# A change to a kernel

A Trainium2 kernel in raw Bass. Each change is traced through the code before it is run; then its result is given, and at the end why.

## The inputs

From the reference program:

~~~python
kernel_name = 'mk_flamingo_gated_d2_seqx_r8_f4dd32'
~~~

The reference program's inputs, by name, type and shape:

~~~text
x: float32 [4, 512, 128]
ctx_1024: float32 [4, 154, 128]
mask_BxSxS2_ik1: int32 [4, 512, 154]
g_xattn: float32 [2]
g_ffn: float32 [2]
L0_xattn_Wq: float32 [16, 128, 8]
L0_xattn_Wk: float32 [16, 128, 8]
L0_xattn_Wv: float32 [16, 128, 8]
L0_xattn_Wu: float32 [128, 128]
L0_xattn_bu: float32 [128]
L0_ffn_Wg: float32 [128, 8]
L0_ffn_W1: float32 [8, 128, 256]
L0_ffn_W2: float32 [8, 256, 128]
L1_xattn_Wq: float32 [128, 128]
L1_xattn_bq: float32 [128]
L1_xattn_Wk: float32 [128, 128]
L1_xattn_bk: float32 [128]
L1_xattn_Wv: float32 [128, 128]
L1_xattn_bv: float32 [128]
L1_xattn_Wr: float32 [128, 128]
L1_xattn_br: float32 [128]
L1_ffn_kernel: bfloat16 [128, 128]
L1_ffn_input_scale: float32 [1]
L1_ffn_kernel_scale: float32 [1]
L1_ffn_bias: bfloat16 [128]
~~~

## The kernel

This version passes the check below. Parts that the changes do not touch are left out, as marked.

~~~python
from contextlib import ExitStack
import concourse.bass as bass
from concourse import mybir
P = 128
ALU = mybir.AluOpType
ACT = mybir.ActivationFunctionType
X = mybir.AxisListType.X
F32 = mybir.dt.float32
BF16 = mybir.dt.bfloat16
F16 = mybir.dt.float16
I32 = mybir.dt.int32
U32 = mybir.dt.uint32
H, DK = 16, 8
HG = 4
NG = H // HG
ROWS = P // HG
MROW = 3 * DK
E_N, F_N = 8, 256
FC = E_N * F_N // P
WS = 64.0
MASKED = -1.0e30
EPS = 1e-5
TWO_PI = 6.283185307179586
TWO_PI_HI = 6.28125
TWO_PI_LO = TWO_PI - TWO_PI_HI
PI = 3.1415925
ROUND = 12582912.0
W_COLS = {}
# ... lines 29 to 34 left out
W_TOTAL = _at
W_EARLY = W_COLS["wg"][0]
C_COLS = {"ident": (0, 128), "lo_q": (128, 129), "lo_k": (129, 130), "one": (130, 131), "iota": (131, 139)}
C_TOTAL = 139
def flamingo_gated(nc, x, ctx_t, mask, wts, w1, w2, kern, kbias, consts, out):
    B, S, D = x.shape
    T = ctx_t.shape[2]
    ST = S // P
    T0 = P
    TR = T - T0
    TH = T // 2
# ... lines 46 to 49 left out
    with ExitStack() as stack:
        def sb(name, shape, dt):
            return stack.enter_context(nc.sbuf_tensor(name, shape, dt))
        def sem(name):
            return stack.enter_context(nc.semaphore(name))
# ... lines 55 to 85 left out
        def w(name):
            a, b = W_COLS[name]
            return w_sb[:, a:b]
        def cst(name):
            a, b = C_COLS[name]
            return c_sb[:, a:b]
# ... lines 92 to 102 left out
        bias_t = sb("bias_t", [P, 2, S], BF16)
# ... lines 104 to 114 left out
        xn0_t = sb("xn0_t", [P, S], F32)
# ... lines 116 to 138 left out
        comb_t = sb("comb_t", [P, S], F16)
# ... lines 140 to 153 left out
        fv = sb("fv", [P, ST * D], F32)
        fe = sb("fe", [P, ST * D], I32)
        fc = sb("fc", [P, ST * D], F32)
        fw = sb("fw", [P, ST * D], F32)
        fq = sb("fq", [P, ST * D], F32)
        fo = sb("fo", [P, ST * D], F32)
        fn = sb("fn", [P, ST * D], F32)
        xq = sb("xq", [P, ST, D], BF16)
        xq_t = sb("xq_t", [P, S], BF16)
        y_s = sb("y_s", [P, ST, D], BF16)
        y_sb = sb("y_sb", [P, ST, D], BF16)
        x4 = sb("x4", [P, ST, D], F32)
        ps = stack.enter_context(nc.psum_tensor("ps", [P, 8, 512], F32))
        def bank(n):
            return ps[:, n, :]
        def bank16(n, dt):
            return ps[:, n, :].bitcast(dt)
        ROWB, SCB, AVB, TRB, BA, BB = (0, 1), (2, 3), 4, 5, 6, 7
        def halves(b):
            return ps[:, b:b + 2, :].rearrange("p a (b t) -> p (a b) t", b=2)[:, :, 0:T]
        k_ps, s1_ps = halves(ROWB[0]), halves(BA)
        consts_in, early_in, late_in, ctx_all_in, w1_in, w2_in, kern_in = map(
            sem, ["consts_in", "early_in", "late_in", "ctx_all_in", "w1_in", "w2_in", "kern_in"])
        zeros_set, ones_set, gates_set, kc_mm, kc_ready, z_mm, z_reduced, khat_ready = map(
            sem, ["zeros_set", "ones_set", "gates_set", "kc_mm", "kc_ready", "z_mm", "z_reduced", "khat_ready"])
        attn_w_set, ffn_w_set, dve_setup, v1_mm, v1_ready = map(
            sem, ["attn_w_set", "ffn_w_set", "dve_setup", "v1_mm", "v1_ready"])
        x_loaded, x_res_loaded, ctx_loaded, mask_loaded, stored = map(
            sem, ["x_loaded", "x_res_loaded", "ctx_loaded", "mask_loaded", "stored"])
        dve_step, pool_step = sem("dve_step"), sem("pool_step")
        DVE_START, DVE_LOOP = 16, 32
        POOL_START, POOL_LOOP = 2, 4
        PER = {
            "ctx_rem_ready": 1, "mask_zero": 1, "bias_ready": 1, "bias_tr": 1, "bias_t_ready": 1,
            "k_mm": 1, "k_hi_ready": 1, "k_ready": 1, "v_mm": 1, "v_ready": 1,
            "var0_ready": 1, "rstd0_ready": 1, "xn0_ready": 1, "xn0_tr": 1, "xn0_t_ready": 1,
            "q_mm": NG, "q_hi_ready": NG, "q_ready": NG,
            "max_mm": 2 * NG * ST, "max_done": 2 * NG * ST, "max_tr": NG, "q_shifted": NG,
# ... lines 192 to 195 left out
            "gate_mm": 1, "gate_read": 1, "gap_ready": 1, "e_gap_ready": 1, "comb_ready": 1, "comb_tr": 1,
            "comb_t_ready": 1, "cbc_mm": E_N, "cbc_ready": E_N, "up_mm": FC, "h_ready": FC, "hc_ready": FC,
            "down_mm": FC, "ffn_t_ready": 1, "ffn_tr": 1, "x2_ready": 1,
            "var2_ready": 1, "rstd2_ready": 1, "xn2_ready": 1, "xn2_tr": 1, "xn2_t_ready": 1, "q1_mm": 1,
# ... lines 200 to 204 left out
        SEM = {name: sem(name) for name in PER}
        def at(name, b, k=None):
            return b * PER[name] + (PER[name] if k is None else k)
        rows = [("row_scores", ST * g + s) for g in range(NG) for s in range(ST)]
        for g in reversed(range(NG)):
            rows.insert(ST * g + ST + (1 if g < NG - 1 else 0), ("max_rows", g))
        prep = [("context", 0), ("bias", 0), ("norm_a", 0), ("k_blocks", 0), ("norm_b", 0), ("v_blocks", 0),
                ("bias_t", 0), ("xn0_t", 0), ("queries", 0), ("queries", 1), ("queries", 2), ("queries", 3)]
        def score_steps(g):
            return [("scores", (HG + 1) * g + j) for j in range(HG + 1)]
        attn = (score_steps(0) + score_steps(1) + [("weighted_v", 0), ("av_copy", 0)]
                + score_steps(2) + [("values_back", 0), ("weighted_v", 1), ("av_copy", 1)]
                + score_steps(3) + [("values_back", 1), ("weighted_v", 2), ("av_copy", 2), ("values_back", 2),
                                    ("weighted_v", 3), ("av_copy", 3), ("values_back", 3), ("project", 0)])
        gate = [("norm_a", 1), ("norm_b", 1), ("xn1_t", 0), ("gate", 0), ("top2", 0), ("combine", 0),
                ("comb_t", 0)] + [("spread", e) for e in range(E_N)]
        ffn = [("up", 0)] + [("ffn", f) for f in range(FC)]
        tail = [("ffn_out", 0), ("norm_a", 2), ("norm_b", 2), ("xn2_t", 0), ("q1", 0), ("s1", 0), ("p1_t", 0),
                ("o1", 0), ("norm_a", 3), ("norm_b", 3), ("quantize", 0), ("xq_t", 0), ("y1", 0)]
        BACK = gate + ffn + tail
        def merged(a, b):
            out, n = [], 0
            for k, step in enumerate(a):
                out.append(step)
                while n < len(b) and (n + 1) * len(a) <= (k + 1) * len(b):
                    out.append(b[n])
                    n += 1
            return out + b[n:]
        early_rows, late_rows = rows[:len(rows) // 2], rows[len(rows) // 2:]
        ALL = merged(gate, early_rows) + merged(ffn, late_rows) + merged(attn + prep, tail)
        prep_names, attn_names = {step for step in prep}, {step for step in rows + attn}
        def run(steps, order, b):
            for name, k in order:
                ahead = 2 if (name, k) in prep_names else 1 if (name, k) in attn_names else 0
                if name in steps and not (isinstance(b, int) and b + ahead >= B):
                    steps[name](b + ahead, k)
        def alone(eng):
            eng.wait_ge(consts_in, 16)
        block = stack.enter_context(nc.Block())
        @block.sync
        def _(sp):
            sp.dma_start(x_in[:, :, :], x_v[0, :, :, :]).then_inc(x_loaded, 16)
            sp.dma_start(w_sb[:, 0:W_EARLY], wts[:, 0:W_EARLY]).then_inc(early_in, 16)
            sp.dma_start(ctx_sb[:, :], ctx_t[0, :, :]).then_inc(ctx_loaded, 16)
            sp.dma_start(c_sb[:, :], consts[:, :]).then_inc(consts_in, 16)
            sp.dma_start(mask_sb[:, :, :], mask_v[0, :, :, :]).then_inc(mask_loaded, 16)
            sp.dma_start(w_sb[:, W_EARLY:W_TOTAL], wts[:, W_EARLY:W_TOTAL]).then_inc(late_in, 16)
            sp.dma_start(ctx_all[:, :, :], ctx_t.rearrange("b d t -> d b t")).then_inc(ctx_all_in, 16)
            sp.dma_start(w1_sb[:, :], w1[:, :]).then_inc(w1_in, 16)
            sp.dma_start(kern_sb[:, :], kern[:, :]).then_inc(kern_in, 16)
            sp.dma_start(kbias_sb[:, :], kbias[:, :]).then_inc(kern_in, 16)
            sp.dma_start(x_res[:, :, :], x_v[0, :, :, :]).then_inc(x_res_loaded, 16)
            sp.dma_start(w2_sb[:, :, :], w2.rearrange("p (c d) -> p c d", d=D)).then_inc(w2_in, 16)
            sp.sem_inc(stored, 1)
            def one(b):
                return b if isinstance(b, int) else bass.ds(b, 1)
            def tokens(v, b):
                return v[b, :, :, :] if isinstance(b, int) else v[bass.ds(b, 1), :, :, :].rearrange(
                    "a p s d -> (a p) s d")
            def load_next(b):
                sp.wait_ge(SEM["v_mm"], at("v_mm", b - 1))
                sp.dma_start(ctx_sb[:, :], ctx_t[b, :, :] if isinstance(b, int) else
                             ctx_t[bass.ds(b, 1), :, :].rearrange("a d t -> (a d) t")).then_inc(ctx_loaded, 16)
                sp.wait_ge(SEM["mask_zero"], at("mask_zero", b - 1))
                sp.dma_start(mask_sb[:, :, :], tokens(mask_v, b)).then_inc(mask_loaded, 16)
                sp.wait_ge(SEM["xn0_ready"], at("xn0_ready", b - 1))
                sp.dma_start(x_in[:, :, :], tokens(x_v, b)).then_inc(x_loaded, 16)
            def load_residual(b):
                sp.wait_ge(SEM["x1_ready"], at("x1_ready", b - 1))
                sp.dma_start(x_res[:, :, :], tokens(x_v, b)).then_inc(x_res_loaded, 16)
            def store(b):
                sp.wait_ge(SEM["x4_ready"], at("x4_ready", b))
                sp.dma_start(tokens(out_v, b), x4[:, :, :]).then_inc(stored, 16)
            load_next(1)
            load_residual(1)
            with sp.Fori(0, B - 2) as i:
                load_next(i + 2)
                store(i)
                load_residual(i + 2)
            store(B - 2)
            store(B - 1)
            sp.wait_ge(stored, 16 * B + 1)
        @block.gpsimd
        def _(pool):
            for t in (wq_rep, wk_rep, ctx_rem, kdiag, krem, neg_max, vaug, vrem, comb):
                nc.gpsimd.memset(t[:], 0.0).then_inc(zeros_set, 1)
            nc.gpsimd.memset(bias_rem[:], MASKED).then_inc(zeros_set, 1)
            nc.gpsimd.memset(half_neg[:], -0.5).then_inc(zeros_set, 1)
            nc.gpsimd.memset(eps[:], EPS).then_inc(zeros_set, 1)
            pool.wait_ge(zeros_set, 12)
            nc.gpsimd.memset(vaug[:, :, DK:DK + 1], 1.0).then_inc(ones_set, 1)
            for j in range(HG):
                pool.wait_ge(ones_set, j + 1)
                nc.gpsimd.memset(vrem[ROWS * j:ROWS * j + ROWS, :, j, DK:DK + 1], 1.0).then_inc(ones_set, 1)
            chain = [0, 0]
            def norm_a(b, n):
                pool.wait_ge(SEM[f"var{n}_ready"], at(f"var{n}_ready", b))
                chain[1] += 1
                nc.gpsimd.tensor_tensor(var_e[:, n, :], mv[:, n, :, 1], eps[:, :], ALU.add).then_inc(pool_step, 1)
                pool.wait_ge(pool_step, chain[0] + chain[1])
                nc.gpsimd.tensor_tensor(rstd[:, n, :], var_e[:, n, :], half_neg[:, :], ALU.pow
                                        ).then_inc(SEM[f"rstd{n}_ready"], 1)
            steps = {"norm_a": norm_a}
            run(steps, prep, -2)
            run(steps, prep, -1)
            assert chain[1] == POOL_START
            with pool.Fori(0, B - 2) as i:
                chain[:] = [POOL_START + i * POOL_LOOP, 0]
                run(steps, ALL, i)
            assert chain[1] == POOL_LOOP
            chain[:] = [POOL_START + (B - 2) * POOL_LOOP, 0]
            run(steps, ALL, B - 2)
            run(steps, BACK, B - 1)
        @block.scalar
        def _(act):
            def context_features():
                act.wait_ge(late_in, 16)
                act.wait_ge(kc_mm, 1)
                nc.scalar.activation(kz[:, :, :].rearrange("p (h b) t -> p h (b t)", h=2),
                                     ps[:, BA:BB + 1, 0:2 * T], ACT.Identity, bias=w("bk1")).then_inc(kc_ready, 1)
            def cosines():
                act.wait_ge(z_reduced, 1)
                nc.scalar.activation(khat[:, :, :], kz_n[:, :, :], ACT.Sin).then_inc(khat_ready, 1)
            def context(b, _):
                act.wait_ge(SEM["k_mm"], at("k_mm", b))
                nc.scalar.activation(k_hi[:, :, :], k_ps, ACT.Identity, bias=cst("one")
                                     ).then_inc(SEM["k_hi_ready"], 1)
            def copy_bias(b, _):
                act.wait_ge(SEM["bias_tr"], at("bias_tr", b))
                nc.scalar.activation(bias_t[:, :, :].rearrange("p a s -> p (a s)"), bank16(TRB, BF16), ACT.Copy
                                     ).then_inc(SEM["bias_t_ready"], 1)
            def copy_xn0(b, _):
                act.wait_ge(SEM["xn0_tr"], at("xn0_tr", b))
                nc.scalar.activation(xn0_t[:, :], bank(TRB), ACT.Copy).then_inc(SEM["xn0_t_ready"], 1)
            def queries(b, g):
                act.wait_ge(SEM["q_mm"], at("q_mm", b, g + 1))
                if g >= 2:
                    act.wait_ge(SEM["q_ready"], at("q_ready", b, g - 1))
                nc.scalar.activation(q_hi[:, g % 2, :], bank(SCB[g % 2]), ACT.Copy
                                     ).then_inc(SEM["q_hi_ready"], 1)
            def scores(b, n):
                g, j = divmod(n, HG + 1)
                act.wait_ge(SEM["score_mm"], at("score_mm", b, n + 1))
                if g >= 2 and j == 0:
                    act.wait_ge(SEM["av_mm"], at("av_mm", b, g - 1))
                nc.scalar.activation(probs_t[:, g % 2, j, :], bank(SCB[n % 2]), ACT.Exp
                                     ).then_inc(SEM["probs_ready"], 1)
            def av_copy(b, g):
                act.wait_ge(SEM["av_mm"], at("av_mm", b, g + 1))
                if g >= 2:
                    act.wait_ge(SEM["av_tr"], at("av_tr", b, g - 1))
                nc.scalar.activation(av_t[:, g % 2, :], bank(AVB), ACT.Copy).then_inc(SEM["av_ready"], 1)
            def project(b, _):
                act.wait_ge(SEM["att_tr"], at("att_tr", b))
                nc.scalar.activation(att_t[:, :], bank(TRB), ACT.Copy).then_inc(SEM["att_t_ready"], 1)
            def copy_xn1(b, _):
                act.wait_ge(SEM["xn1_tr"], at("xn1_tr", b))
                nc.scalar.activation(xn_hi[:, :], bank(BA), ACT.Copy).then_inc(SEM["xhi_ready"], 1)
            def top2(b, _):
                act.wait_ge(SEM["gap_ready"], at("gap_ready", b))
                nc.scalar.activation(e_gap[:, :], gap[:, :], ACT.Exp, scale=1.0 / WS
                                     ).then_inc(SEM["e_gap_ready"], 1)
            def comb_turn(b, _):
                act.wait_ge(SEM["comb_tr"], at("comb_tr", b))
                nc.scalar.activation(comb_t[:, :], bank16(BA, F16)[:, 0:S], ACT.Copy
                                     ).then_inc(SEM["comb_t_ready"], 1)
            def spread(b, e):
                act.wait_ge(SEM["cbc_mm"], at("cbc_mm", b, e + 1))
                nc.scalar.activation(cbc[:, e, :], bank((BB, BA)[e % 2]), ACT.Copy).then_inc(SEM["cbc_ready"], 1)
            def silu(b, f):
                act.wait_ge(SEM["up_mm"], at("up_mm", b, f + 1))
                if f >= 3:
                    act.wait_ge(SEM["hc_ready"], at("hc_ready", b, f - 2))
                nc.scalar.activation(h_sb[:, f % 3, :], bank(BA), ACT.Silu, scale=1.0 / WS
                                     ).then_inc(SEM["h_ready"], 1)
            def ffn_step(b, f):
                if f + 1 < FC:
                    silu(b, f + 1)
            def ffn_out(b, _):
                act.wait_ge(SEM["down_mm"], at("down_mm", b))
                nc.scalar.activation(ffn_t[:, :], bank(BB), ACT.Copy).then_inc(SEM["ffn_t_ready"], 1)
            def copy_xn2(b, _):
                act.wait_ge(SEM["xn2_tr"], at("xn2_tr", b))
                nc.scalar.activation(xn_t[:, :], bank(BB), ACT.Copy).then_inc(SEM["xn2_t_ready"], 1)
            def q1(b, _):
                act.wait_ge(SEM["q1_mm"], at("q1_mm", b))
                nc.scalar.activation(q1_t[:, :], bank(BA), ACT.Identity, bias=w("bq1")
                                     ).then_inc(SEM["q1_ready"], 1)
            def s1(b, _):
                act.wait_ge(SEM["nmax1_ready"], at("nmax1_ready", b))
                for s in range(ST):
                    nc.scalar.activation(p1[:, s, :], s1_ps[:, s, :], ACT.Exp, bias=nmax1[:, s:s + 1],
                                         accum_out=sum1[:, s:s + 1]).then_inc(SEM["p1_ready"], 1)
            def copy_p1(b, _):
                act.wait_ge(SEM["p1_tr"], at("p1_tr", b))
                nc.scalar.activation(p1_t[0:TH, 0, :], ps[0:TH, BA, :], ACT.Copy).then_inc(SEM["p1a_ready"], 1)
            def copy_xq(b, _):
                act.wait_ge(SEM["xq_tr"], at("xq_tr", b))
                nc.scalar.activation(xq_t[:, :], bank16(BB, BF16)[:, 0:S], ACT.Copy
                                     ).then_inc(SEM["xq_t_ready"], 1)
            def y1(b, _):
                act.wait_ge(SEM["y1_mm"], at("y1_mm", b))
                nc.scalar.activation(y_s[:, :, :].rearrange("p s d -> p (s d)"), bank(BA), ACT.Copy,
                                     scale=s_prod[:, 0:1]).then_inc(SEM["y1_ready"], 1)
            steps = {
                "context": context, "bias_t": copy_bias, "xn0_t": copy_xn0, "queries": queries, "scores": scores,
                "av_copy": av_copy, "project": project, "xn1_t": copy_xn1, "top2": top2, "comb_t": comb_turn,
                "spread": spread, "up": silu, "ffn": ffn_step, "ffn_out": ffn_out, "xn2_t": copy_xn2, "q1": q1,
                "s1": s1, "p1_t": copy_p1, "xq_t": copy_xq, "y1": y1,
            }
            act.wait_ge(early_in, 16)
            nc.scalar.activation(gates[:, :], w("g"), ACT.Tanh).then_inc(gates_set, 1)
            act.wait_ge(consts_in, 16)
            run(steps, prep, -2)
            context_features()
            cosines()
            run(steps, rows + attn, -1)
            run(steps, prep, -1)
            with act.Fori(0, B - 2) as i:
                run(steps, ALL, i)
            run(steps, ALL, B - 2)
            run(steps, BACK, B - 1)
        @block.vector
        def _(dve):
            setup = [0]
            def set_up(ins):
                setup[0] += 1
                ins.then_inc(dve_setup, 1)
                dve.wait_ge(dve_setup, setup[0])
            def round_e4m3(step, v, n, dst):
                step(nc.vector.tensor_scalar(fe[:, 0:n], v.bitcast(I32), 0x7F800000, None, ALU.bitwise_and))
                step(nc.vector.tensor_scalar(fc[:, 0:n], fe[:, 0:n].bitcast(F32), 2.0 ** -6, 1.5 * 2.0 ** 20,
                                             ALU.max, ALU.mult))
                step(nc.vector.tensor_tensor(fw[:, 0:n], v, fc[:, 0:n], ALU.add))
                step(nc.vector.tensor_tensor(fq[:, 0:n], fw[:, 0:n], fc[:, 0:n], ALU.subtract))
                step(nc.vector.tensor_tensor(fo[:, 0:n], fq[:, 0:n], fq[:, 0:n], ALU.mult))
                step(nc.vector.tensor_scalar(fn[:, 0:n], fo[:, 0:n], 448.0 ** 2, 3.0e38, ALU.is_gt, ALU.mult))
                step(nc.vector.tensor_scalar(fo[:, 0:n], fn[:, 0:n], 3.0e38, 0.0, ALU.mult, ALU.mult))
                return nc.vector.tensor_tensor(dst, fo[:, 0:n], fq[:, 0:n], ALU.add)
            scale = float(DK) ** -0.25
            dve.wait_ge(early_in, 16)
            dve.wait_ge(zeros_set, 12)
            for dst, src in ((wk_rep, "wk0"), (wq_rep, "wq0")):
                for r in range(3):
                    nc.vector.tensor_scalar(dst[:, :, DK * r:DK * r + DK],
                                            w(src).rearrange("p (h k) -> p h k", k=DK), scale, None, ALU.mult)
            dve.wait_ge(consts_in, 16)
            nc.vector.tensor_copy(ident16[:, :], ident)
            nc.vector.tensor_copy(identb[:, :], ident).then_inc(attn_w_set, 1)
            nc.vector.tensor_tensor(sel[:, :, :],
                                    ident[:, 0:E_N].unsqueeze(2).broadcast_to([P, E_N, P]),
                                    ident[:, E_N:2 * E_N].unsqueeze(2).broadcast_to([P, E_N, P]), ALU.add)
            dve.wait_ge(ones_set, HG + 1)
            def cosine_arguments():
                dve.wait_ge(late_in, 16)
                dve.wait_ge(z_mm, 1)
                zf = kz[:, :, :].rearrange("p b t -> p (b t)")
                rf = kz_n[:, :, :].rearrange("p b t -> p (b t)")
                nf = kz_k[:, :, :].rearrange("p b t -> p (b t)")
                set_up(nc.vector.tensor_scalar(kz[:, :, :].rearrange("p (h b) t -> p h (b t)", h=2),
                                               ps[:, BA:BB + 1, 0:2 * T], w("br1"), None, ALU.add))
                set_up(nc.vector.tensor_scalar(zf, zf, TWO_PI / 4, None, ALU.add))
                set_up(nc.vector.tensor_scalar(nf, zf, 1.0 / TWO_PI, ROUND, ALU.mult, ALU.add))
                set_up(nc.vector.tensor_scalar(nf, nf, ROUND, None, ALU.subtract))
                set_up(nc.vector.scalar_tensor_tensor(out=rf, in0=nf, scalar=-TWO_PI_HI, in1=zf,
                                                      op0=ALU.mult, op1=ALU.add))
                set_up(nc.vector.scalar_tensor_tensor(out=zf, in0=nf, scalar=-TWO_PI_LO, in1=rf,
                                                      op0=ALU.mult, op1=ALU.add))
                nc.vector.tensor_scalar(rf, zf, PI, -PI, ALU.min, ALU.max).then_inc(z_reduced, 1)
            def second_values():
                dve.wait_ge(v1_mm, 1)
                nc.vector.tensor_tensor(
                    v1[0:TH, :, :, :].rearrange("p b c d -> p (b c) d"),
                    ps[0:TH, BA:BB + 1, :].rearrange("p a (c d) -> p (a c) d", d=D),
                    w("bv1")[0:TH, :].unsqueeze(1).broadcast_to([TH, 2 * B, D]), ALU.add).then_inc(v1_ready, 1)
            def ffn_weights():
                set_up(nc.vector.tensor_scalar(wg_s[:, :], w("wg"), WS, None, ALU.mult))
                set_up(nc.vector.tensor_copy(wg_hi[:, :], wg_s[:, :]))
                nc.vector.tensor_tensor(wg_lo[:, :], wg_s[:, :], wg_hi[:, :], ALU.subtract)
                dve.wait_ge(w1_in, 16)
                w1_hf = w1_hi[:, :, :].rearrange("p c f -> p (c f)")
                w1_lf = w1_lo[:, :, :].rearrange("p c f -> p (c f)")
                set_up(nc.vector.tensor_scalar(w1_s[:, :], w1_sb[:, :], WS, None, ALU.mult))
                set_up(nc.vector.tensor_copy(w1_hf, w1_s[:, :]))
                nc.vector.tensor_tensor(w1_lf, w1_s[:, :], w1_hf, ALU.subtract).then_inc(ffn_w_set, 1)
                set_up(nc.vector.reciprocal(s_inv[:, :], w("s")))
                nc.vector.tensor_tensor(s_prod[:, :], w("s")[:, 0:1], w("s")[:, 1:2], ALU.mult)
                dve.wait_ge(kern_in, 32)
                set_up(nc.vector.tensor_scalar(fv[:, 0:P], kern_sb[:, :], s_inv[:, 1:2], None, ALU.mult))
                set_up(round_e4m3(set_up, fv[:, 0:P], P, kern_q[:, :]))
                dve.wait_ge(gates_set, 1)
            chain = [0, 0]
            def settled(ins):
                chain[1] += 1
                ins.then_inc(dve_step, 1)
                dve.wait_ge(dve_step, chain[0] + chain[1])
            def norm_source(n):
                return (x_in, x1, x2, x3)[n]
            def norm_a(b, n):
                if n == 0:
                    dve.wait_ge(x_loaded, b * 16 + 16)
# ... lines 506 to 514 left out
                last.then_inc(SEM[f"var{n}_ready"], 1)
            def norm_b(b, n):
                dve.wait_ge(SEM[f"rstd{n}_ready"], at(f"rstd{n}_ready", b))
                by = rstd[:, n, :]
                if n == 0:
                    settled(nc.vector.tensor_tensor(rstd_q[:, :], rstd[:, 0, :], keep[:, :], ALU.mult))
                    by = rstd_q
                dst = (xn0, xn, xn, xb)[n]
                for s in range(ST):
                    last = nc.vector.tensor_scalar(dst[:, s, :], norm_source(n)[:, s, :], mv[:, n, s, 0:1],
                                                   by[:, s:s + 1], ALU.subtract, ALU.mult)
                last.then_inc(SEM[f"xn{n}_ready"], 1)
            def context(b, _):
                dve.wait_ge(ctx_loaded, b * 16 + 16)
                nc.vector.tensor_copy(ctx_rem[:, :, 0:TR],
                                      ctx_sb[:, T0:T].unsqueeze(1).broadcast_to([P, HG, TR])
                                      ).then_inc(SEM["ctx_rem_ready"], 1)
            def mask_bias(b, _):
                dve.wait_ge(mask_loaded, b * 16 + 16)
                nc.vector.tensor_scalar(is_zero[:, :, :], mask_sb[:, :, :], 0.0, None, ALU.is_equal
                                        ).then_inc(SEM["mask_zero"], 1)
                dve.wait_ge(SEM["mask_zero"], at("mask_zero", b))
                settled(nc.vector.tensor_reduce(all_zero[:, :], is_zero[:, :, :], X, ALU.min))
                settled(nc.vector.tensor_scalar(keep[:, :], all_zero[:, :], -1.0, 1.0, ALU.mult, ALU.add))
                settled(nc.vector.tensor_scalar(fill[:, :], keep[:, :], MASKED, None, ALU.mult))
                nc.vector.tensor_tensor(bias_st[:, :, :], is_zero[:, :, :],
                                        fill[:, :].unsqueeze(2).broadcast_to([P, ST, T]), ALU.mult)
                for j in range(HG):
                    last = nc.vector.tensor_tensor(bias_rem[:, :, j, 0:TR], is_zero[:, :, T0:T],
                                                   fill[:, :].unsqueeze(2).broadcast_to([P, ST, TR]), ALU.mult)
                last.then_inc(SEM["bias_ready"], 1)
            def k_blocks(b, _):
                dve.wait_ge(SEM["k_hi_ready"], at("k_hi_ready", b))
                for j in range(HG):
                    r = slice(ROWS * j, ROWS * j + ROWS)
                    last = nc.vector.scalar_tensor_tensor(out=kdiag[r, :, j, :], in0=k_hi[r, :, :],
                                                          scalar=cst("lo_k")[r, :], in1=k_ps[r, :, :],
                                                          op0=ALU.mult, op1=ALU.add)
                settled(last)
                for j in range(HG):
                    r = slice(ROWS * j, ROWS * j + ROWS)
                    last = nc.vector.tensor_copy(krem[r, :, j, 0:TR], kdiag[r, :, j, T0:T])
                last.then_inc(SEM["k_ready"], 1)
            def v_blocks(b, _):
                dve.wait_ge(SEM["v_mm"], at("v_mm", b))
                vb = bank(SCB[0])
# ... lines 561 to 566 left out
                last.then_inc(SEM["v_ready"], 1)
            def queries(b, g):
                dve.wait_ge(SEM["q_hi_ready"], at("q_hi_ready", b, g + 1))
                nc.vector.scalar_tensor_tensor(out=qst[:, g, :], in0=q_hi[:, g % 2, :], scalar=cst("lo_q"),
                                               in1=bank(SCB[g % 2]), op0=ALU.mult, op1=ALU.add
                                               ).then_inc(SEM["q_ready"], 1)
            def row_max(b, n):
                g, s = divmod(n, ST)
                for h in range(2):
                    dve.wait_ge(SEM["max_mm"], at("max_mm", b, 2 * n + h + 1))
                    nc.vector.tensor_reduce(
                        neg_max[:, g, s, :].rearrange("p (j r) -> p j r", r=ROWS)[:, 2 * h:2 * h + 2, MROW],
                        bank(ROWB[h])[:, 0:2 * T].rearrange("p (h t) -> p h t", t=T),
                        X, ALU.max, negate=True).then_inc(SEM["max_done"], 1)
            def shift(b, g):
                dve.wait_ge(SEM["max_tr"], at("max_tr", b, g + 1))
                nc.vector.tensor_tensor(qst[:, g, :], qst[:, g, :], bank16(TRB, F16)[:, 0:S], ALU.add
                                        ).then_inc(SEM["q_shifted"], 1)
# ... lines 585 to 602 left out
            def low_part(b, _):
                dve.wait_ge(SEM["xhi_ready"], at("xhi_ready", b))
                nc.vector.tensor_tensor(xn_lo[:, :], bank(BA), xn_hi[:, :], ALU.subtract
                                        ).then_inc(SEM["xlo_ready"], 1)
            def top2(b, _):
                dve.wait_ge(SEM["gate_mm"], at("gate_mm", b))
                nc.vector.tensor_copy(logits[:, :, :], bank(BB)[:, 0:ST * E_N].rearrange("p (s e) -> p s e", e=E_N)
# ... lines 610 to 620 left out
                settled(nc.vector.tensor_copy(top_f[:, :, :], top_i[:, :, 0:2]))
            def combine(b, _):
                dve.wait_ge(SEM["e_gap_ready"], at("e_gap_ready", b))
                settled(nc.vector.tensor_scalar(gw[:, 0, :], e_gap[:, :], 1.0, None, ALU.add))
# ... lines 625 to 650 left out
            def ffn_step(b, f):
                if f + 1 < FC:
                    weigh(b, f + 1)
            def ffn_out(b, _):
                dve.wait_ge(SEM["ffn_tr"], at("ffn_tr", b))
                nc.vector.scalar_tensor_tensor(out=x2[:, :, :].rearrange("p s d -> p (s d)"), in0=bank(BA),
                                               scalar=gates[:, 1:2],
                                               in1=x1[:, :, :].rearrange("p s d -> p (s d)"),
                                               op0=ALU.mult, op1=ALU.add).then_inc(SEM["x2_ready"], 1)
            def s1(b, _):
                dve.wait_ge(SEM["s1_mm"], at("s1_mm", b))
                nc.vector.tensor_reduce(nmax1[:, :], s1_ps, X, ALU.max, negate=True
                                        ).then_inc(SEM["nmax1_ready"], 1)
            def copy_p1(b, _):
                dve.wait_ge(SEM["p1_ready"], at("p1_ready", b))
                settled(nc.vector.reciprocal(r1[:, :], sum1[:, :]))
                nc.vector.tensor_scalar(r1g[:, :], r1[:, :], gates[:, 2:3], None, ALU.mult)
                dve.wait_ge(SEM["p1_tr"], at("p1_tr", b))
                nc.vector.tensor_copy(p1_t[0:TH, 1, :], ps[0:TH, BB, :]).then_inc(SEM["p1b_ready"], 1)
# ... lines 670 to 677 left out
            def quantize(b, _):
                dve.wait_ge(SEM["xn3_ready"], at("xn3_ready", b))
                settled(nc.vector.tensor_scalar(fv[:, :], xb[:, :, :].rearrange("p s d -> p (s d)"),
                                                s_inv[:, 0:1], None, ALU.mult))
                round_e4m3(settled, fv[:, :], ST * D, xq[:, :, :].rearrange("p s d -> p (s d)")
                           ).then_inc(SEM["xq_ready"], 1)
            def y1(b, _):
                dve.wait_ge(SEM["y1_ready"], at("y1_ready", b))
                settled(nc.vector.tensor_tensor(y_sb[:, :, :], y_s[:, :, :],
                                                kbias_sb[:, :].unsqueeze(1).broadcast_to([P, ST, D]), ALU.add))
                dve.wait_ge(stored, b * 16 + 1)
                nc.vector.scalar_tensor_tensor(out=x4[:, :, :], in0=y_sb[:, :, :], scalar=gates[:, 3:4],
                                               in1=x3[:, :, :], op0=ALU.mult, op1=ALU.add
                                               ).then_inc(SEM["x4_ready"], 1)
            steps = {
                "context": context, "bias": mask_bias, "norm_a": norm_a, "norm_b": norm_b, "k_blocks": k_blocks,
                "v_blocks": v_blocks, "queries": queries, "row_scores": row_max, "max_rows": shift,
                "values_back": normalize, "project": project, "xn1_t": low_part, "top2": top2,
                "combine": combine, "up": weigh, "ffn": ffn_step, "ffn_out": ffn_out, "s1": s1, "p1_t": copy_p1,
                "o1": o1, "quantize": quantize, "y1": y1,
            }
            run(steps, prep, -2)
            cosine_arguments()
            run(steps, rows, -1)
            second_values()
            ffn_weights()
            run(steps, attn, -1)
            run(steps, prep, -1)
            assert chain[1] == DVE_START, chain[1]
            with dve.Fori(0, B - 2) as i:
                chain[:] = [DVE_START + i * DVE_LOOP, 0]
                run(steps, ALL, i)
            assert chain[1] == DVE_LOOP, chain[1]
            chain[:] = [DVE_START + (B - 2) * DVE_LOOP, 0]
            run(steps, ALL, B - 2)
            run(steps, BACK, B - 1)
        @block.tensor
        def _(pe):
            def transposes(dst, src, idn):
                for s in range(ST):
                    last = nc.tensor.transpose(dst[:, P * s:P * s + P], src[:, s, :], idn)
                return last
            def context_features():
                pe.wait_ge(late_in, 16)
                pe.wait_ge(ctx_all_in, 16)
                for h in range(2):
                    last = nc.tensor.matmul(ps[:, BA + h, 0:2 * T], w("wk1"),
                                            ctx_all[:, 2 * h:2 * h + 2, :].rearrange("p b t -> p (b t)"),
                                            start=True, stop=True)
                last.then_inc(kc_mm, 1)
            def context_projections():
                pe.wait_ge(kc_ready, 1)
                for h in range(2):
                    last = nc.tensor.matmul(ps[:, BA + h, 0:2 * T], w("wr1"),
                                            kz[:, 2 * h:2 * h + 2, :].rearrange("p b t -> p (b t)"),
                                            start=True, stop=True)
                last.then_inc(z_mm, 1)
            def second_values():
                pe.wait_ge(z_reduced, 1)
                for b in range(B):
                    for c in range(2):
                        o = ps[0:TH, BA + b // 2, D * (2 * (b % 2) + c):D * (2 * (b % 2) + c + 1)]
                        last = nc.tensor.matmul(o, ctx_all[:, b, TH * c:TH * c + TH], w("wv1"),
                                                start=True, stop=True)
                last.then_inc(v1_mm, 1)
            def context(b, _):
                pe.wait_ge(ctx_loaded, b * 16 + 16)
                for g in range(NG):
# ... lines 746 to 753 left out
            def turn_bias(b, _):
                pe.wait_ge(SEM["bias_ready"], at("bias_ready", b))
                t = bank16(TRB, BF16)
                transposes(t[:, 0:S], bias_st[:, :, 0:T0], identb[:, :])
                transposes(t[:, S:2 * S], bias_rem[:, :, :, :].rearrange("p s j r -> p s (j r)"), identb[:, :]
                           ).then_inc(SEM["bias_tr"], 1)
            def turn_xn0(b, _):
                pe.wait_ge(SEM["xn0_ready"], at("xn0_ready", b))
                pe.wait_ge(SEM["bias_t_ready"], at("bias_t_ready", b))
                transposes(bank(TRB), xn0, ident).then_inc(SEM["xn0_tr"], 1)
            def queries(b, g):
                if g == 0:
                    pe.wait_ge(SEM["xn0_t_ready"], at("xn0_t_ready", b))
# ... lines 767 to 769 left out
                nc.tensor.matmul(bank(SCB[g % 2]), wq_rep[:, HG * g:HG * g + HG, :].rearrange("p h r -> p (h r)"),
                                 xn0_t[:, :], start=True, stop=True).then_inc(SEM["q_mm"], 1)
            def row_scores(b, n):
                g, s = divmod(n, ST)
                if s == 0:
# ... lines 775 to 777 left out
                for h in range(2):
# ... lines 779 to 784 left out
                    nc.tensor.matmul(o.rearrange("p (h t) -> p h t", h=2), identb[:, :],
                                     bias_st[:, s, :].unsqueeze(1).broadcast_to([P, 2, T]),
                                     start=False, stop=True).then_inc(SEM["max_mm"], 1)
            def max_rows(b, g):
                pe.wait_ge(SEM["max_done"], at("max_done", b, 2 * ST * (g + 1)))
                if g >= 1:
                    pe.wait_ge(SEM["q_shifted"], at("q_shifted", b, g))
                transposes(bank16(TRB, F16)[:, 0:S], neg_max[:, g, :, :], ident16[:, :]
                           ).then_inc(SEM["max_tr"], 1)
# ... lines 794 to 831 left out
            def turn_xn1(b, _):
                pe.wait_ge(SEM["xn1_ready"], at("xn1_ready", b))
                transposes(bank(BA), xn, ident).then_inc(SEM["xn1_tr"], 1)
# ... lines 835 to 843 left out
            def comb_turn(b, _):
                pe.wait_ge(SEM["comb_ready"], at("comb_ready", b))
                transposes(bank16(BA, F16)[:, 0:S], comb, ident16[:, :]).then_inc(SEM["comb_tr"], 1)
            def spread(b, e):
                if e == 0:
                    pe.wait_ge(SEM["comb_t_ready"], at("comb_t_ready", b))
                if e >= 2:
                    pe.wait_ge(SEM["cbc_ready"], at("cbc_ready", b, e - 1))
                nc.tensor.matmul(bank((BB, BA)[e % 2]), sel[:, e, :], comb_t[:, :], start=True, stop=True
                                 ).then_inc(SEM["cbc_mm"], 1)
# ... lines 854 to 862 left out
            def ffn_step(b, f):
                if f + 1 < FC:
                    up(b, f + 1)
                pe.wait_ge(SEM["hc_ready"], at("hc_ready", b, f + 1))
                nc.tensor.matmul(bank(BB), w2_sb[:, f, :], hc_sb[:, f % 3, :], start=(f == 0),
                                 stop=(f == FC - 1)).then_inc(SEM["down_mm"], 1)
            def ffn_out(b, _):
                pe.wait_ge(SEM["ffn_t_ready"], at("ffn_t_ready", b))
                transposes(bank(BA), ffn_t[:, :].rearrange("p (s q) -> p s q", q=P), ident
                           ).then_inc(SEM["ffn_tr"], 1)
            def turn_xn2(b, _):
                pe.wait_ge(SEM["xn2_ready"], at("xn2_ready", b))
                transposes(bank(BB), xn, ident).then_inc(SEM["xn2_tr"], 1)
            def q1(b, _):
                pe.wait_ge(SEM["xn2_t_ready"], at("xn2_t_ready", b))
                nc.tensor.matmul(bank(BA), w("wq1"), xn_t[:, :], start=True, stop=True
                                 ).then_inc(SEM["q1_mm"], 1)
            def s1(b, _):
                pe.wait_ge(SEM["q1_ready"], at("q1_ready", b))
                for s in range(ST):
                    keys = khat[:, b, :] if isinstance(b, int) else khat[:, bass.ds(b, 1), :].rearrange(
                        "p b t -> p (b t)")
                    last = nc.tensor.matmul(s1_ps[:, s, :], q1_t[:, P * s:P * s + P], keys, start=True, stop=True)
                last.then_inc(SEM["s1_mm"], 1)
# ... lines 887 to 903 left out
            def turn_xq(b, _):
                pe.wait_ge(SEM["xq_ready"], at("xq_ready", b))
                transposes(bank16(BB, BF16)[:, 0:S], xq, identb[:, :]).then_inc(SEM["xq_tr"], 1)
            def y1(b, _):
                pe.wait_ge(SEM["xq_t_ready"], at("xq_t_ready", b))
                for s in range(ST):
                    last = nc.tensor.matmul(bank(BA)[:, D * s:D * s + D], xq_t[:, P * s:P * s + P], kern_q[:, :],
                                            start=True, stop=True)
                last.then_inc(SEM["y1_mm"], 1)
            steps = {
                "context": context, "bias_t": turn_bias, "xn0_t": turn_xn0, "queries": queries,
                "row_scores": row_scores, "max_rows": max_rows, "scores": scores, "weighted_v": weighted_v,
                "values_back": values_back, "project": project, "xn1_t": turn_xn1, "gate": gate_logits,
                "comb_t": comb_turn, "spread": spread, "up": up, "ffn": ffn_step, "ffn_out": ffn_out,
                "xn2_t": turn_xn2, "q1": q1, "s1": s1, "p1_t": turn_p1, "o1": o1, "xq_t": turn_xq, "y1": y1,
            }
            pe.wait_ge(attn_w_set, 1)
            run(steps, prep, -2)
            context_features()
            context_projections()
            run(steps, rows, -1)
            second_values()
            run(steps, attn, -1)
            run(steps, prep, -1)
            pe.wait_ge(v1_ready, 1)
            pe.wait_ge(ffn_w_set, 1)
            pe.wait_ge(w2_in, 16)
            pe.wait_ge(khat_ready, 1)
            with pe.Fori(0, B - 2) as i:
                run(steps, ALL, i)
            run(steps, ALL, B - 2)
            run(steps, BACK, B - 1)
def kernel(**inputs):
    import numpy as _np
    import concourse.bacc as _bacc
    from concourse import mybir as _mybir
    from concourse.bass_utils import run_bass_kernel_spmd as _run
    a = {n: _np.asarray(v) for n, v in inputs.items()}
    def rows(v):
        return _np.broadcast_to(v.reshape(1, -1), (P, v.size))
    def heads(v):
        return v.transpose(1, 0, 2).reshape(P, P)
    parts = {
        "wq0": heads(a["L0_xattn_Wq"]), "wk0": heads(a["L0_xattn_Wk"]), "wv0": heads(a["L0_xattn_Wv"]),
        "wu0": a["L0_xattn_Wu"], "bu0": rows(a["L0_xattn_bu"]),
        "g": rows(_np.stack([a["g_xattn"], a["g_ffn"]], 1)),
        "s": rows(_np.concatenate([a["L1_ffn_input_scale"], a["L1_ffn_kernel_scale"]])),
        "wg": a["L0_ffn_Wg"], "wq1": a["L1_xattn_Wq"], "wk1": a["L1_xattn_Wk"], "wv1": a["L1_xattn_Wv"],
        "wr1": a["L1_xattn_Wr"], "bq1": a["L1_xattn_bq"].reshape(P, 1), "bk1": a["L1_xattn_bk"].reshape(P, 1),
        "br1": a["L1_xattn_br"].reshape(P, 1), "bv1": rows(a["L1_xattn_bv"]),
    }
    wts = _np.concatenate([parts[n] for n in W_COLS], 1)
    row = _np.arange(P) % ROWS
    part = row // DK
    consts = _np.zeros((P, C_TOTAL), _np.float32)
    consts[:, 0:P] = _np.eye(P)
    consts[:, C_COLS["lo_q"][0]] = -(part == 1).astype(_np.float32)
    consts[:, C_COLS["lo_k"][0]] = (row == MROW).astype(_np.float32) - (part == 2)
    consts[:, C_COLS["one"][0]] = row == MROW
    consts[:, slice(*C_COLS["iota"])] = _np.arange(E_N)
    arrays = {
        "x": a["x"],
        "ctx_t": a["ctx_1024"].transpose(0, 2, 1),
        "mask": a["mask_BxSxS2_ik1"],
        "wts": wts,
        "w1": a["L0_ffn_W1"].transpose(1, 0, 2).reshape(P, -1),
        "w2": a["L0_ffn_W2"].reshape(FC, P, P).transpose(1, 0, 2).reshape(P, -1),
        "kern": a["L1_ffn_kernel"],
        "kbias": rows(a["L1_ffn_bias"]),
        "consts": consts,
    }
    arrays = {n: _np.ascontiguousarray(v) for n, v in arrays.items()}
    nc = _bacc.Bacc("TRN2", target_bir_lowering=False, num_devices=1)
    args = [nc.dram_tensor(n, v.shape, _mybir.dt.from_np(v.dtype), kind="ExternalInput").ap()
            for n, v in arrays.items()]
    out = nc.dram_tensor("out", a["x"].shape, F32, kind="ExternalOutput").ap()
    flamingo_gated(nc, *args, out)
    return _run(nc, [arrays], core_ids=[0]).results[0]["out"]
~~~

## The check

Each version is built for the chip and then run in the instruction-level simulator with its race detector on. The run must end, and the outputs must be finite and agree with the reference within bounds. A version can fail by a data race, a semaphore race, a deadlock, NaN or inf, wrong values, a read of memory that it has not written, or a refusal by the build. The simulator fills memory that was never written with NaN and refuses most reads of bytes that still belong to an earlier tile.

## Change 1, to the kernel above

~~~diff
--- before.py
+++ after.py
@@ -157,7 +157,6 @@
         fw = sb("fw", [P, ST * D], F32)
         fq = sb("fq", [P, ST * D], F32)
         fo = sb("fo", [P, ST * D], F32)
-        fn = sb("fn", [P, ST * D], F32)
         xq = sb("xq", [P, ST, D], BF16)
         xq_t = sb("xq_t", [P, S], BF16)
         y_s = sb("y_s", [P, ST, D], BF16)
@@ -181,8 +180,9 @@
         x_loaded, x_res_loaded, ctx_loaded, mask_loaded, stored = map(
             sem, ["x_loaded", "x_res_loaded", "ctx_loaded", "mask_loaded", "stored"])
         dve_step, pool_step = sem("dve_step"), sem("pool_step")
-        DVE_START, DVE_LOOP = 16, 32
-        POOL_START, POOL_LOOP = 2, 4
+        DVE_START, DVE_LOOP = 17, 30
+        POOL_START, POOL_LOOP = 3, 4
+        ROWS_EARLY = 10
         PER = {
             "ctx_rem_ready": 1, "mask_zero": 1, "bias_ready": 1, "bias_tr": 1, "bias_t_ready": 1,
             "k_mm": 1, "k_hi_ready": 1, "k_ready": 1, "v_mm": 1, "v_ready": 1,
@@ -208,35 +208,33 @@
         rows = [("row_scores", ST * g + s) for g in range(NG) for s in range(ST)]
         for g in reversed(range(NG)):
             rows.insert(ST * g + ST + (1 if g < NG - 1 else 0), ("max_rows", g))
-        prep = [("context", 0), ("bias", 0), ("norm_a", 0), ("k_blocks", 0), ("norm_b", 0), ("v_blocks", 0),
-                ("bias_t", 0), ("xn0_t", 0), ("queries", 0), ("queries", 1), ("queries", 2), ("queries", 3)]
+        prep_norm = [("mask", 0), ("norm_a", 0), ("norm_b", 0)]
+        prep_kv = [("context", 0), ("bias", 0), ("k_blocks", 0), ("v_blocks", 0), ("bias_t", 0)]
+        prep_q = [("xn0_t", 0), ("queries", 0), ("queries", 1), ("queries", 2), ("queries", 3)]
+        prep = prep_norm + prep_kv + prep_q
         def score_steps(g):
             return [("scores", (HG + 1) * g + j) for j in range(HG + 1)]
         attn = (score_steps(0) + score_steps(1) + [("weighted_v", 0), ("av_copy", 0)]
                 + score_steps(2) + [("values_back", 0), ("weighted_v", 1), ("av_copy", 1)]
                 + score_steps(3) + [("values_back", 1), ("weighted_v", 2), ("av_copy", 2), ("values_back", 2),
                                     ("weighted_v", 3), ("av_copy", 3), ("values_back", 3), ("project", 0)])
-        gate = [("norm_a", 1), ("norm_b", 1), ("xn1_t", 0), ("gate", 0), ("top2", 0), ("combine", 0),
-                ("comb_t", 0)] + [("spread", e) for e in range(E_N)]
+        norm1 = [("norm_a", 1), ("norm_b", 1), ("xn1_t", 0)]
+        gate = [("gate", 0), ("top2", 0), ("combine", 0), ("comb_t", 0)] + [("spread", e) for e in range(E_N)]
         ffn = [("up", 0)] + [("ffn", f) for f in range(FC)]
         tail = [("ffn_out", 0), ("norm_a", 2), ("norm_b", 2), ("xn2_t", 0), ("q1", 0), ("s1", 0), ("p1_t", 0),
                 ("o1", 0), ("norm_a", 3), ("norm_b", 3), ("quantize", 0), ("xq_t", 0), ("y1", 0)]
-        BACK = gate + ffn + tail
-        def merged(a, b):
-            out, n = [], 0
-            for k, step in enumerate(a):
-                out.append(step)
-                while n < len(b) and (n + 1) * len(a) <= (k + 1) * len(b):
-                    out.append(b[n])
-                    n += 1
-            return out + b[n:]
-        early_rows, late_rows = rows[:len(rows) // 2], rows[len(rows) // 2:]
-        ALL = merged(gate, early_rows) + merged(ffn, late_rows) + merged(attn + prep, tail)
-        prep_names, attn_names = {step for step in prep}, {step for step in rows + attn}
+        def woven(*chains):
+            placed = [(start + (end - start) * k / len(steps), n, k, step)
+                      for n, (steps, start, end) in enumerate(chains) for k, step in enumerate(steps)]
+            return [step for _, _, _, step in sorted(placed)]
+        GATING = woven((gate, 0, 12), (rows[:ROWS_EARLY], 0, 12))
+        EXPERTS = woven((ffn, 0, 30), (rows[ROWS_EARLY:], 0, 20), (prep_norm, 20, 30))
+        ATTENTION = woven((tail, 0, 32), (attn, 0, 32), (norm1, 32, 38), (prep_kv, 31, 34), (prep_q, 33, 38))
+        LOOP = GATING + EXPERTS + ATTENTION
         def run(steps, order, b):
             for name, k in order:
-                ahead = 2 if (name, k) in prep_names else 1 if (name, k) in attn_names else 0
-                if name in steps and not (isinstance(b, int) and b + ahead >= B):
+                ahead = 2 if (name, k) in prep else 1 if (name, k) in rows + attn + norm1 else 0
+                if name in steps and not (isinstance(b, int) and not 0 <= b + ahead < B):
                     steps[name](b + ahead, k)
         def alone(eng):
             eng.wait_ge(consts_in, 16)
@@ -306,15 +304,15 @@
                                         ).then_inc(SEM[f"rstd{n}_ready"], 1)
             steps = {"norm_a": norm_a}
             run(steps, prep, -2)
-            run(steps, prep, -1)
+            run(steps, LOOP, -1)
             assert chain[1] == POOL_START
             with pool.Fori(0, B - 2) as i:
                 chain[:] = [POOL_START + i * POOL_LOOP, 0]
-                run(steps, ALL, i)
+                run(steps, LOOP, i)
             assert chain[1] == POOL_LOOP
             chain[:] = [POOL_START + (B - 2) * POOL_LOOP, 0]
-            run(steps, ALL, B - 2)
-            run(steps, BACK, B - 1)
+            run(steps, LOOP, B - 2)
+            run(steps, LOOP, B - 1)
         @block.scalar
         def _(act):
             def context_features():
@@ -418,12 +416,11 @@
             run(steps, prep, -2)
             context_features()
             cosines()
-            run(steps, rows + attn, -1)
-            run(steps, prep, -1)
+            run(steps, LOOP, -1)
             with act.Fori(0, B - 2) as i:
-                run(steps, ALL, i)
-            run(steps, ALL, B - 2)
-            run(steps, BACK, B - 1)
+                run(steps, LOOP, i)
+            run(steps, LOOP, B - 2)
+            run(steps, LOOP, B - 1)
         @block.vector
         def _(dve):
             setup = [0]
@@ -437,9 +434,7 @@
                                              ALU.max, ALU.mult))
                 step(nc.vector.tensor_tensor(fw[:, 0:n], v, fc[:, 0:n], ALU.add))
                 step(nc.vector.tensor_tensor(fq[:, 0:n], fw[:, 0:n], fc[:, 0:n], ALU.subtract))
-                step(nc.vector.tensor_tensor(fo[:, 0:n], fq[:, 0:n], fq[:, 0:n], ALU.mult))
-                step(nc.vector.tensor_scalar(fn[:, 0:n], fo[:, 0:n], 448.0 ** 2, 3.0e38, ALU.is_gt, ALU.mult))
-                step(nc.vector.tensor_scalar(fo[:, 0:n], fn[:, 0:n], 3.0e38, 0.0, ALU.mult, ALU.mult))
+                step(nc.vector.tensor_scalar(fo[:, 0:n], fq[:, 0:n], 7.2e35, 0.0, ALU.mult, ALU.mult))
                 return nc.vector.tensor_tensor(dst, fo[:, 0:n], fq[:, 0:n], ALU.add)
             scale = float(DK) ** -0.25
             dve.wait_ge(early_in, 16)
@@ -529,7 +524,7 @@
                 nc.vector.tensor_copy(ctx_rem[:, :, 0:TR],
                                       ctx_sb[:, T0:T].unsqueeze(1).broadcast_to([P, HG, TR])
                                       ).then_inc(SEM["ctx_rem_ready"], 1)
-            def mask_bias(b, _):
+            def mask_rows(b, _):
                 dve.wait_ge(mask_loaded, b * 16 + 16)
                 nc.vector.tensor_scalar(is_zero[:, :, :], mask_sb[:, :, :], 0.0, None, ALU.is_equal
                                         ).then_inc(SEM["mask_zero"], 1)
@@ -537,6 +532,7 @@
                 settled(nc.vector.tensor_reduce(all_zero[:, :], is_zero[:, :, :], X, ALU.min))
                 settled(nc.vector.tensor_scalar(keep[:, :], all_zero[:, :], -1.0, 1.0, ALU.mult, ALU.add))
                 settled(nc.vector.tensor_scalar(fill[:, :], keep[:, :], MASKED, None, ALU.mult))
+            def mask_bias(b, _):
                 nc.vector.tensor_tensor(bias_st[:, :, :], is_zero[:, :, :],
                                         fill[:, :].unsqueeze(2).broadcast_to([P, ST, T]), ALU.mult)
                 for j in range(HG):
@@ -690,27 +686,26 @@
                                                in1=x3[:, :, :], op0=ALU.mult, op1=ALU.add
                                                ).then_inc(SEM["x4_ready"], 1)
             steps = {
-                "context": context, "bias": mask_bias, "norm_a": norm_a, "norm_b": norm_b, "k_blocks": k_blocks,
-                "v_blocks": v_blocks, "queries": queries, "row_scores": row_max, "max_rows": shift,
+                "context": context, "mask": mask_rows, "bias": mask_bias, "norm_a": norm_a, "norm_b": norm_b,
+                "k_blocks": k_blocks, "v_blocks": v_blocks, "queries": queries, "row_scores": row_max, "max_rows": shift,
                 "values_back": normalize, "project": project, "xn1_t": low_part, "top2": top2,
                 "combine": combine, "up": weigh, "ffn": ffn_step, "ffn_out": ffn_out, "s1": s1, "p1_t": copy_p1,
                 "o1": o1, "quantize": quantize, "y1": y1,
             }
             run(steps, prep, -2)
             cosine_arguments()
-            run(steps, rows, -1)
+            run(steps, GATING + EXPERTS, -1)
             second_values()
             ffn_weights()
-            run(steps, attn, -1)
-            run(steps, prep, -1)
+            run(steps, ATTENTION, -1)
             assert chain[1] == DVE_START, chain[1]
             with dve.Fori(0, B - 2) as i:
                 chain[:] = [DVE_START + i * DVE_LOOP, 0]
-                run(steps, ALL, i)
+                run(steps, LOOP, i)
             assert chain[1] == DVE_LOOP, chain[1]
             chain[:] = [DVE_START + (B - 2) * DVE_LOOP, 0]
-            run(steps, ALL, B - 2)
-            run(steps, BACK, B - 1)
+            run(steps, LOOP, B - 2)
+            run(steps, LOOP, B - 1)
         @block.tensor
         def _(pe):
             def transposes(dst, src, idn):
@@ -921,18 +916,17 @@
             run(steps, prep, -2)
             context_features()
             context_projections()
-            run(steps, rows, -1)
+            run(steps, GATING + EXPERTS, -1)
             second_values()
-            run(steps, attn, -1)
-            run(steps, prep, -1)
+            run(steps, ATTENTION, -1)
             pe.wait_ge(v1_ready, 1)
             pe.wait_ge(ffn_w_set, 1)
             pe.wait_ge(w2_in, 16)
             pe.wait_ge(khat_ready, 1)
             with pe.Fori(0, B - 2) as i:
-                run(steps, ALL, i)
-            run(steps, ALL, B - 2)
-            run(steps, BACK, B - 1)
+                run(steps, LOOP, i)
+            run(steps, LOOP, B - 2)
+            run(steps, LOOP, B - 1)
 def kernel(**inputs):
     import numpy as _np
     import concourse.bacc as _bacc
~~~

### Trace

1. The diff, hunk by hunk.
 - Buffer `fn` is removed.
 - `DVE_START, DVE_LOOP` go 16, 32 to 17, 30. `POOL_START` goes 2 to 3. `ROWS_EARLY = 10` is added.
 - `prep` is split into `prep_norm`, `prep_kv`, `prep_q`. `norm1` is split from `gate`. `merged` is replaced by `woven`, which sorts on a computed position. `LOOP = GATING + EXPERTS + ATTENTION` replaces `ALL` and `BACK`. `run` also skips negative samples, and `norm1` runs one sample ahead.
 - Pool, scalar, vector and tensor programs run `LOOP` at -1, i, B-2 and B-1. Vector and tensor split the -1 run around `second_values`.
 - `round_e4m3` replaces three steps by one multiply by 7.2e35 and 0.0, through `fo`.
 - `mask_bias` is split into `mask_rows` (`is_zero`, `all_zero`, `keep`, `fill`) and `mask_bias` (`bias_st`, `bias_rem`). The vector `steps` table gains "mask".

2. Is the new rounding the same function? 448 * 7.2e35 = 3.2256e38 is below the fp32 maximum of 3.40e38, so times 0.0 it gives a zero. The next e4m3-spaced value, 480, gives 3.456e38, which overflows to inf, and inf * 0.0 is NaN. The old form gave NaN exactly above 448 as well: 3.0e38 * 3.0e38 * 0.0. Both then add `fq`. A negative `fq` gives -0.0, which changes nothing in the sum. `fn` has no printed reader left. This place closes.

3. Do the step counts hold? `quantize` had 1 + 7 settled steps and now has 1 + 5, so 32 becomes 30. For the start, the `LOOP` run at -1 adds `norm1` for sample 0. Printed `norm_b` at n=1 and `low_part` settle nothing, so 16 to 17 asks one settled step of `norm_a`, whose lines are partly left out; the prep count of 1 + 1 + 3 + 1 = 6 twice, plus four in attention, fits 16. Pool: `norm_a` for samples 0 and 1 at n=0 and sample 0 at n=1 is 3, then 4 per trip. The counts agree.

4. Does every sample get every step? The loads of `cosine_arguments` view `kz` as 2 banks of 2*T, and `second_values` uses `BA + b // 2`, so B is 4. Steps with ahead 2: sample 0 from the separate prep run, 1 from -1, 2 and 3 from the loop. Ahead 1: sample 0 from -1, 1 and 2 from the loop, 3 from B-2. Ahead 0: 0 and 1 in the loop, 2, then 3. At -1, ahead-0 steps fall on sample -1 and are skipped by `not 0 <= b + ahead < B`. Coverage is complete.

5. Are the loads early enough for the moved `prep_norm`? In the -1 run, mask and norm of sample 1 need `load_next(1)`, which needs `v_mm`, `mask_zero` and `xn0_ready` at 1, all from the first prep. In trip 0, sample 2 needs `load_next(2)`, behind `load_residual(1)` (x1_ready of 0, from the -1 run) and `v_mm` of 1. In trip 1, sample 3 needs `store(0)` and x1_ready of 1, both from trip 0. No cycle arises from the loads, provided the -1 run ends.

6. Is `xn0` overwritten too early? `norm_b` for sample 1 writes `xn0` during EXPERTS. Its reader `turn_xn0(0)` precedes `q_mm` of sample 0, and the vector engine passed `q_hi_ready` in `queries` of sample 0. That wait closes it. `bias_st` is rewritten after `row_max` has waited for all `max_mm` of the previous sample, which closes that too. `keep` is now rewritten before `normalize` of the previous sample; `normalize` is left out, so nothing is claimed of it.

7. The woven order near the end of ATTENTION, from `start + (end - start) * k / len(steps)`:
 - tail, 13 steps over 0 to 32: its last, `y1`, is at 32*12/13 = 29.54.
 - attn has 20 scores, 4 `weighted_v`, 4 `av_copy`, 4 `values_back` and `project`, 33 steps: `values_back` 3 is at 30.06 and `project` at 31.03.
 - prep_kv, 5 steps over 31 to 34: context 31.0, bias 31.6, k_blocks 32.2, v_blocks 32.8, bias_t 33.4.
 - prep_q, 5 steps over 33 to 38: xn0_t 33.0, queries 34, 35, 36, 37.
 - norm1, 3 steps over 32 to 38: 32, 34, 36.
 Sorted: context, project, bias, norm_a 1, k_blocks, v_blocks, **xn0_t (33.0), bias_t (33.4)**, norm_b 1, queries 0, and so on. The old `prep` list, and the new one in the -2 run, put bias_t before xn0_t.

8. Does anything need bias_t first? On the tensor queue, `turn_xn0` has `pe.wait_ge(SEM["bias_t_ready"], at("bias_t_ready", b))` before its transposes into `TRB`. In the -1 run prep has ahead 2, so b = 1 and the wait is for 1*1 + 1 = 2. After the first prep, `bias_t_ready` is 1.

9. Who raises it to 2? Only `copy_bias(1)` on the scalar engine, after `act.wait_ge(SEM["bias_tr"], 2)`. `bias_tr` is raised only by `turn_bias(1)`, which sits behind `turn_xn0(1)` in the tensor program. The tensor sequencer is held at the wait and never reaches it. The scalar program is also ordered `copy_xn0(1)` first, which waits for `xn0_tr` of 2, raised only by the stuck `turn_xn0(1)`. Neither has another source.

10. Can the stuck wait be met by another count or skipped? The step is in the tensor `steps` table, sample 1 is within 0 to 3, and each semaphore rises once per sample. The wait cannot be met.

11. Could something fail before it? The build asserts hold by step 3. The first prep runs in the good order. GATING and EXPERTS at -1 carry only rows and `prep_norm`, whose loads and printed overwrites of `xn0` and `bias_st` close in steps 5 and 6. No certain earlier fault shows.

12. Weighing: the cycle between `turn_xn0(1)` and `turn_bias(1)` is certain on every schedule and comes before the main loop starts. The open point on `keep` would only matter if `normalize` read it, and is unproven. The forecast is a deadlock in the -1 run, with the tensor engine waiting for `bias_t_ready` to reach 2.

Verdict before the run: it deadlocks (chance of passing: 3 in 100).

### Result

The version deadlocked.

~~~text
DeadlockException: Deadlock detected!
simulate(): machine quiescent with 40 timeline(s) still parked — deadlock:
  core 0 I-1089: parked on SemWait { wait: SyncWait { sync_type: semaphore, id: 143, ant_name: Some("q_hi_ready"), wait_mode: sem_ge_imm, wait_value: Some(5), wait_reg: None }, receive_overhead_ns: 7 }
  core 0 I-159: parked on SemWait { wait: SyncWait { sync_type: semaphore, id: 137, ant_name: Some("var0_ready"), wait_mode: sem_ge_reg, wait_value: None, wait_reg: Some("Pool_tmp_156") }, receive_overhead_ns: 35 }
  core 0 I-2368: parked on SemWait { wait: SyncWait { sync_type: semaphore, id: 131, ant_name: Some("bias_t_ready"), wait_mode: sem_ge_imm, wait_value: Some(2), wait_reg: None }, receive_overhead_ns: 29 }
[cut]
~~~

## Trying a fix

Steps 7 to 9 found it: `bias_t_ready` value 2 is `turn_xn0(1)`; `q_hi_ready` value 5 is vector `queries(1, 0)` behind it. A repair can place all of `prep_kv` before `xn0_t`. Starting it at 31.1 also restores `project` before `context`, the same kind of slip.

~~~diff
--- before.py
+++ after.py
@@ -230,5 +230,5 @@
         GATING = woven((gate, 0, 12), (rows[:ROWS_EARLY], 0, 12))
         EXPERTS = woven((ffn, 0, 30), (rows[ROWS_EARLY:], 0, 20), (prep_norm, 20, 30))
-        ATTENTION = woven((tail, 0, 32), (attn, 0, 32), (norm1, 32, 38), (prep_kv, 31, 34), (prep_q, 33, 38))
+        ATTENTION = woven((tail, 0, 32), (attn, 0, 32), (norm1, 32, 38), (prep_kv, 31.1, 33.1), (prep_q, 33, 38))
         LOOP = GATING + EXPERTS + ATTENTION
         def run(steps, order, b):
~~~

`prep_kv` now falls at 31.1, 31.5, 31.9, 32.3 and 32.7, so `project` (31.03) precedes it and `bias_t` precedes `xn0_t` (33.0) on every engine. No step is added or lost, so both counts stand. The remaining risk is a hazard hidden by the deadlock: `norm1` one sample ahead, or left-out readers of `keep` and of the banks. The printed waits around `BA`, `xn0` and `bias_st` hold, so a pass is likely. Chance of passing: 85 in 100.

The patched version passed the check.

The run confirms that the deadlock is gone; the patched version was not run on a chip. The patch cures the fault and keeps the weave. It gives up `context` ahead of `project`. The try calls that "the same kind of slip", a guess at left-out lines: no printed wait makes `context` need `project`, and no run tested the start of 31.1 alone. An end of 33 alone already puts `bias_t` before `xn0_t`.

## Why change 1 failed

The deciding rule is in the code: each queue runs its steps in list order, and `turn_xn0` waits for a count whose only producer, for that sample, stands later in the same order. The kernel before the change kept `prep` as one list, and `merged` preserves its order. A chip would hang too. The Trainium skill's page on debugging hangs names an unsatisfiable set of semaphore waits as a usual cause; the failing version was not run on one.

The trace in hindsight. Steps 7 to 9 decided it, and they hold.

Step 3 rested partly on left-out lines of `norm_a`, `v_blocks` and the attention steps. The program reached the simulator, so the start and loop assertions held.

The doubt of steps 6 and 12 about `keep` rested on the unseen `normalize`. The patched version keeps `prep_norm` at the same place in EXPERTS, so it has the same early rewrite, and the check accepted it there. The failing run itself does not settle that point.

To carry over. When an ordered step list is split into chains placed by computed positions, work out the position of every step whose semaphore wait is fed by a step of another chain. A wait deadlocks when its only producer, on whatever engine, depends on a step that stands behind the wait on the waiting queue. Here `turn_xn0` at 33.0 waited on the tensor queue for `copy_bias` of the scalar engine, which needs `turn_bias`, at 33.4 on that same tensor queue.
